# First-batch slot schedule of the attention and MoE kernel: slots for input transposes, routing logits, projections, square root and sigmoids, and the place of the route-bias add on VectorE

A Trainium2 kernel in raw Bass, reviewed for correctness before it was run.

## The reference

~~~python
import numpy as np
import jax
import jax.numpy as jnp
def _softmax(x, axis=-1):
    return jax.nn.softmax(x, axis=axis)
def _gelu(x):
    return jax.nn.gelu(x, approximate=True)
def _silu(x):
    return jax.nn.silu(x)
def _sigmoid(x):
    return jax.nn.sigmoid(x)
def _layernorm(x, axis=-1, eps=1e-05):
    m = jnp.mean(x, axis=axis, keepdims=True)
    v = jnp.var(x, axis=axis, keepdims=True)
    return (x - m) / jnp.sqrt(v + eps)
def _scatter_add(tgt, idx, src, axis=0):
    return tgt.at[idx].add(src)
def _segment_sum(src, seg, n):
    return jax.ops.segment_sum(src, seg, n)
kernel_name = 'mk_prb_d1_jaxref_r8_b3f696'
def setup_inputs(seed: int=0):
    np.random.seed(seed)
    _w = jnp.asarray
    def _L0_attn_setup():
        import jax, jax.numpy as jnp
        import numpy as np
        B, S, DM = (2, 256, 128)
        H, F = (16, 16)
        DH = DM // H
        EPS = 1e-09
        X_NORM = float(np.sqrt(np.sqrt(F)))
        X2_NORM = float(np.sqrt(F))
        def feature_map(x):
            x2 = (x[..., :, None] * x[..., None, :]).reshape(*x.shape[:-1], F * F)
            x2 = x2 / jnp.sqrt(jnp.asarray(2.0, x.dtype))
            ones = jnp.ones_like(x[..., :1])
            return jnp.concatenate([ones, x / X_NORM, x2 / X2_NORM], axis=-1)
        key = jax.random.key(seed)
        k0, k1, k2, k3, k4 = jax.random.split(key, 5)
        hidden_states = jax.random.normal(k0, (B, S, DM), dtype=jnp.float32)
        scale = 1.0 / np.sqrt(DM)
        Wq = jax.random.normal(k1, (DM, H * F), dtype=jnp.float32) * scale
        Wk = jax.random.normal(k2, (DM, H * F), dtype=jnp.float32) * scale
        Wv = jax.random.normal(k3, (DM, H * DH), dtype=jnp.float32) * scale
        Wo = jax.random.normal(k4, (H * DH, DM), dtype=jnp.float32) * scale
        return {'hidden_states': hidden_states, 'Wq': Wq, 'Wk': Wk, 'Wv': Wv, 'Wo': Wo}
    _L0_attn_in = _L0_attn_setup()
    def _L0_ffn_setup():
        import jax, jax.numpy as jnp
        import numpy as np
        H = 128
        I = 64
        E = 8
        K = 2
        SI = I * 2
        B, S = (2, 128)
        def _mlp(x, gw, uw, dw):
            return jax.nn.silu(x @ gw.T) * (x @ uw.T) @ dw.T
        key = jax.random.key(seed)
        ks = jax.random.split(key, 9)
        s = 0.02
        return {'x': jax.random.normal(ks[0], (B, S, H), jnp.float32), 'gate_w': jax.random.normal(ks[1], (E, H), jnp.float32) * s, 'lb_bias': jnp.zeros((E,), jnp.float32), 'expert_gate_w': jax.random.normal(ks[2], (E, I, H), jnp.float32) * s, 'expert_up_w': jax.random.normal(ks[3], (E, I, H), jnp.float32) * s, 'expert_down_w': jax.random.normal(ks[4], (E, H, I), jnp.float32) * s, 'shared_gate_w': jax.random.normal(ks[5], (SI, H), jnp.float32) * s, 'shared_up_w': jax.random.normal(ks[6], (SI, H), jnp.float32) * s, 'shared_down_w': jax.random.normal(ks[7], (H, SI), jnp.float32) * s}
    _L0_ffn_in = _L0_ffn_setup()
    _d = {'L0_attn_hidden_states': _L0_attn_in['hidden_states'], 'L0_attn_Wq': _L0_attn_in['Wq'], 'L0_attn_Wk': _L0_attn_in['Wk'], 'L0_attn_Wv': _L0_attn_in['Wv'], 'L0_attn_Wo': _L0_attn_in['Wo'], 'L0_ffn_gate_w': _L0_ffn_in['gate_w'], 'L0_ffn_lb_bias': _L0_ffn_in['lb_bias'], 'L0_ffn_expert_gate_w': _L0_ffn_in['expert_gate_w'], 'L0_ffn_expert_up_w': _L0_ffn_in['expert_up_w'], 'L0_ffn_expert_down_w': _L0_ffn_in['expert_down_w'], 'L0_ffn_shared_gate_w': _L0_ffn_in['shared_gate_w'], 'L0_ffn_shared_up_w': _L0_ffn_in['shared_up_w'], 'L0_ffn_shared_down_w': _L0_ffn_in['shared_down_w']}
    _x0 = _d['L0_attn_hidden_states']
    _d['L0_attn_hidden_states'] = jax.random.normal(jax.random.fold_in(jax.random.key(seed), 1), (16, 512, 128), dtype=_x0.dtype)
    del _x0
    return _d
def reference(L0_attn_hidden_states, L0_attn_Wq, L0_attn_Wk, L0_attn_Wv, L0_attn_Wo, L0_ffn_gate_w, L0_ffn_lb_bias, L0_ffn_expert_gate_w, L0_ffn_expert_up_w, L0_ffn_expert_down_w, L0_ffn_shared_gate_w, L0_ffn_shared_up_w, L0_ffn_shared_down_w):
    def _L0_attn_ref(hidden_states, Wq, Wk, Wv, Wo):
        import jax, jax.numpy as jnp
        import numpy as np
        B, S, DM = (2, 256, 128)
        H, F = (16, 16)
        DH = DM // H
        EPS = 1e-09
        X_NORM = float(np.sqrt(np.sqrt(F)))
        X2_NORM = float(np.sqrt(F))
        def feature_map(x):
            x2 = (x[..., :, None] * x[..., None, :]).reshape(*x.shape[:-1], F * F)
            x2 = x2 / jnp.sqrt(jnp.asarray(2.0, x.dtype))
            ones = jnp.ones_like(x[..., :1])
            return jnp.concatenate([ones, x / X_NORM, x2 / X2_NORM], axis=-1)
        b, s, _ = hidden_states.shape
        q = (hidden_states @ Wq).reshape(b, s, H, F).transpose(0, 2, 1, 3)
        k = (hidden_states @ Wk).reshape(b, s, H, F).transpose(0, 2, 1, 3)
        v = (hidden_states @ Wv).reshape(b, s, H, DH).transpose(0, 2, 1, 3)
        q = feature_map(q)
        k = feature_map(k)
        qk = jnp.einsum('bhsd,bhtd->bhst', q, k)
        qk = jnp.tril(qk)
        qkv = jnp.einsum('bhst,bhtv->bhsv', qk, v)
        denom = jnp.einsum('bhsd,bhsd->bhs', q, jnp.cumsum(k, axis=2))
        out = qkv / (denom[..., None] + EPS)
        out = out.transpose(0, 2, 1, 3).reshape(b, s, H * DH)
        return out @ Wo
    def _L0_ffn_ref(x, gate_w, lb_bias, expert_gate_w, expert_up_w, expert_down_w, shared_gate_w, shared_up_w, shared_down_w):
        import jax, jax.numpy as jnp
        import numpy as np
        H = 128
        I = 64
        E = 8
        K = 2
        SI = I * 2
        B, S = (2, 128)
        def _mlp(x, gw, uw, dw):
            return jax.nn.silu(x @ gw.T) * (x @ uw.T) @ dw.T
        b, s, h = x.shape
        xf = x.reshape(-1, h)
        logits = xf @ gate_w.T + lb_bias
        scores = jax.nn.sigmoid(logits.astype(jnp.float32))
        topw, topi = jax.lax.top_k(scores, K)
        topw = (topw / (topw.sum(-1, keepdims=True) + 1e-08)).astype(x.dtype)
        out = jnp.zeros_like(xf)
        for e in range(E):
            m = topi == e
            sel = m.any(axis=-1)
            cnt = m.sum()
            wmean = (topw * m).sum() / jnp.maximum(cnt, 1).astype(topw.dtype)
            y = _mlp(xf, expert_gate_w[e], expert_up_w[e], expert_down_w[e])
            out = out + jnp.where(sel[:, None], y * wmean, jnp.zeros((), x.dtype))
        out = out.reshape(b, s, h)
        out = out + _mlp(x, shared_gate_w, shared_up_w, shared_down_w)
        return out
    x = L0_attn_hidden_states
    xn = _layernorm(x, axis=-1)
    x = x + _L0_attn_ref(xn, L0_attn_Wq, L0_attn_Wk, L0_attn_Wv, L0_attn_Wo) + _L0_ffn_ref(xn, L0_ffn_gate_w, L0_ffn_lb_bias, L0_ffn_expert_gate_w, L0_ffn_expert_up_w, L0_ffn_expert_down_w, L0_ffn_shared_gate_w, L0_ffn_shared_up_w, L0_ffn_shared_down_w)
    return x
_drawn_inputs = setup_inputs
def setup_inputs(seed=0):
    import zlib
    import numpy as np
    out = dict(_drawn_inputs(seed))
    spreads = {'L0_ffn_lb_bias': (0.0, 0.8)}
    factors = {'L0_ffn_gate_w': 8.0,
     'L0_ffn_expert_gate_w': 8.0,
     'L0_ffn_expert_up_w': 8.0,
     'L0_ffn_expert_down_w': 8.0,
     'L0_ffn_shared_gate_w': 8.0,
     'L0_ffn_shared_up_w': 8.0,
     'L0_ffn_shared_down_w': 8.0}
    for name, (base, spread) in spreads.items():
        noise = np.random.default_rng([zlib.crc32(name.encode()), seed]).standard_normal(out[name].shape)
        drawn = base * np.exp(spread * noise) if base else spread * noise
        out[name] = jnp.asarray(drawn.astype(out[name].dtype))
    for name, factor in factors.items():
        out[name] = (out[name] * factor).astype(out[name].dtype)
    return out
~~~

## The kernel before

This version passed the check below.

Parts that the change does not touch are left out, as marked.

~~~python
import concourse.bass as bass
from concourse import mybir
from contextlib import ExitStack
NB, S, D = 16, 512, 128
H, F, DV = 16, 16, 8
E, I = 8, 64
P = 128
NC = S // P
NT = NB * NC
GROUP = 4
NG = H // GROUP
UNITS = GROUP + 1
SLOTS = NG * UNITS
OCT = 8
NOCT = H // OCT
TILES = E * I // P + 1
HID = TILES * P
PARTS = 3
Q_SLOTS = (0, 1, 2, 0, 1, 0)
K_SLOTS = (0, 0, 0, 1, 1, 2)
KROWS = F * len(Q_SLOTS)
VW = 32
LN_EPS, TOP_EPS, ATT_EPS = 1e-5, 1e-8, 1e-9
MASKS = 2 * GROUP + 1
PAIRS, QUADS, HALVES = NB // 2, NB // 4, 2
X_GROUPS = ((0, 1), (1, 4), (4, PAIRS))
PAIR_SLOT = (None, 2, 3, 4, 8, 9, 10, 11)
LOGIT_SLOT = (3, 5, 10, 12)
V_SLOT, PROJECT_SLOTS = 1, (6, 7, 13, 14)
ROOT_SLOT = 6
SEL_SLOT = 1
SIGMOID_SLOT = (8, 14)
POOL_CHUNKS = (1, 1, 1)
WQ, WK, WV = 0, H * F, 2 * H * F
GATE = WV + H * DV
UP = GATE + HID
WCOLS = UP + HID
def moe_attention_program(nc, x, w_in, w_v, w_o, w_down, w_route, route_bias, out):
    fp32, bf16, fp32r, i32 = mybir.dt.float32, mybir.dt.bfloat16, mybir.dt.float32r, mybir.dt.int32
    ALU, ACT, AX = mybir.AluOpType, mybir.ActivationFunctionType, mybir.AxisListType
    ctx = ExitStack()
    with ctx:
        def sb(name, shape, dt=fp32):
            return ctx.enter_context(nc.sbuf_tensor(name, shape, dt))
        def sem(name):
            return ctx.enter_context(nc.semaphore(name))
        def scratch(name, shape, dt=fp32):
            return nc.dram_tensor(name, shape, dt, kind="Internal").ap()
        sums_d = scratch("sums", [DV + 1, H, S])
        recip_d = scratch("recip", [H, S])
        sel_d = scratch("choices", [NB, E, S], bf16)
        xnT = sb("xnT", [P, NB * S])
        wts = sb("wts", [P, 2, UNITS, 1024])
        q_st = sb("q_stack", [KROWS, NOCT, OCT, S], bf16)
        k_st = sb("k_stack", [KROWS, NOCT, OCT, S], bf16)
        qk_parts = sb("qk_parts", [P, 2 * NOCT, PARTS, S], bf16)
        rest = sb("rest", [P, 2, S])
        w_hi, w_lo = sb("w_hi", [P, WCOLS], fp32r), sb("w_lo", [P, WCOLS], fp32r)
        wv_s, wo_s = sb("wv", [P, H * DV]), sb("wo", [P, D])
        wd_s = sb("wd", [P, TILES, D])
        wr_s, bias_s = sb("wr", [P, VW]), sb("route_bias_s", [P, E])
        xa_hi, xa_lo = sb("xa_hi", [P, S], fp32r), sb("xa_lo", [P, S], fp32r)
        xb_hi, xb_lo = sb("xb_hi", [P, S], fp32r), sb("xb_lo", [P, S], fp32r)
        xv = sb("xv", [P, S])
        vp = sb("v_padded", [P, NC, H, VW])
        raw = sb("raw_sums", [P, NG, S])
        w_raw = raw[:].rearrange("p g s -> p (g s)")[:, 0:WCOLS]
        num, rec, cum, att = sb("num", [P, S]), sb("rec", [P, S]), sb("cum", [P, S]), sb("att", [P, S])
        den, denr, count = sb("den", [P, S // OCT]), sb("denr", [P, S // OCT]), sb("count", [P, S // OCT])
        count_i = sb("count_i", [P, S // OCT], i32)
        ones = sb("ones", [P, S])
        sil = sb("sil", [P, 2, S])
        hid = sb("hid", [P, TILES, S])
        xres, y = sb("xres", [P, NC, D]), sb("y", [P, NC, D])
        ident = sb("ident", [P, P])
        sel = sb("sel", [P, NB, E, NC])
        selT = sb("selT", [P, QUADS, P], bf16)
        chosen = sb("chosen", [P, TILES - 1, S], bf16)
        logit = sb("logit", [P, NT, E])
        stat = sb("stat", [P, NT, 6])
        mean, var, rstd, tmp = (sb(n, [P, NT]) for n in ("mean", "var", "rstd", "tmp"))
        m1, m2, t1, sw = (sb(n, [P, NT]) for n in ("m1", "m2", "t1", "sw"))
        order = sb("order", [P, E])
        per_e, wmean = sb("per_e", [P, HALVES, 2, E]), sb("wmean", [P, 2, E])
        score, one1, one2, rt = (hid[:, n, :].rearrange("p (c e) -> p c e", e=E) for n in range(4))
        quad_logits = sil[:, 0, :]
        xn = [t[:].rearrange("p (c d) -> p c d", d=D) for t in (num, cum, rec, att)]
        ps_s = ctx.enter_context(nc.psum_tensor("ps_s", [P, 2, 1024], fp32))
        ps_av = ctx.enter_context(nc.psum_tensor("ps_av", [P, S], fp32))
        ps_x = [ctx.enter_context(nc.psum_tensor(f"ps_x{n}", [P, S], fp32)) for n in range(3)]
        (B_VT, B_G0, B_U0, B_G1, B_V, B_U1, B_G2, B_U2, B_G3, B_U3, B_G4, B_U4,
         B_Q0, B_K0, B_Q1, B_K1, B_OUT) = (ps_x[n % 3] for n in range(1, 18))
        B_G, B_U, B_P = (B_G0, B_G1, B_G2, B_G3, B_G4), (B_U0, B_U1, B_U2, B_U3, B_U4), (B_Q0, B_K0, B_Q1, B_K1)
        x_in = [sem(f"x_in{g}") for g in range(len(X_GROUPS))]
        wp_in, wp_hi, wp_split, xn_pool_step, xn_pool = (sem(n) for n in (
            "wp_in", "wp_hi", "wp_split", "xn_pool_step", "xn_pool"))
        wmean_copied, quad_ps, quad_ready = sem("wmean_copied"), sem("quad_ps"), sem("quad_ready")
        rstd_ready = sem("rstd_ready")
        w_in_sem, xt_ready, xn_ready, stats_step, rstd_step = (sem(n) for n in (
            "w_in_sem", "xt_ready", "xn_ready", "stats_step", "rstd_step"))
        biased = sem("biased")
        var_ready, sqrt_ready, xnT_ready, logits_ps, logits_ready = (sem(n) for n in (
            "var_ready", "sqrt_ready", "xnT_ready", "logits_ps", "logits_ready"))
        scores_e, route_step, per_e_ready, wmean_ps, wd_ready = (sem(n) for n in (
            "scores_e", "route_step", "per_e_ready", "wmean_ps", "wd_ready"))
        consts, const_step, w_split, w_split_hi, sel_ready = (sem(n) for n in (
            "consts", "const_step", "w_split", "w_split_hi", "sel_ready"))
        table_ready = sem("table_ready")
        turns = sem("turns")
        scores_ready = sem("scores_ready")
        squares_ready = sem("squares_ready")
        masked = sem("masked")
        av_ready = sem("av_ready")
        raw_ready = sem("raw_ready")
        selT_ps, selT_ready, sel_out, chosen_in, hid_masked = (sem(n) for n in (
            "selT_ps", "selT_ready", "sel_out", "chosen_in", "hid_masked"))
        vt_ps, cum_ready = sem("vt_ps"), sem("cum_ready")
        gate_ps, up_ps, silu_ready, hid_ready = sem("gate_ps"), sem("up_ps"), sem("silu_ready"), sem("hid_ready")
        v_ps, vp_ready = sem("v_ps"), sem("vp_ready")
        qk_ps, part0_ready, rest_ready, part1_ready, part2_ready = (sem(n) for n in (
            "qk_ps", "part0_ready", "rest_ready", "part1_ready", "part2_ready"))
        xb_hi_ready, xb_ready, xa_hi_ready, xa_ready, xv_ready = (sem(n) for n in (
            "xb_hi_ready", "xb_ready", "xa_hi_ready", "xa_ready", "xv_ready"))
        den_sum, recip_ready, num_sum, att_ready, out_ps, y_ready = (sem(n) for n in (
            "den_sum", "recip_ready", "num_sum", "att_ready", "out_ps", "y_ready"))
        stack_in = [sem(f"stack_in{o}") for o in range(NOCT)]
        STACK_DMAS = 2 * len(Q_SLOTS)
        xres_in, sums_out, num_in, den_in, recip_out, rec_in, y_out = (sem(n) for n in (
            "xres_in", "sums_out", "num_in", "den_in", "recip_out", "rec_in", "y_out"))
        block = ctx.enter_context(nc.Block())
        def batch_cols(b):
            return bass.ds(b * S, S) if not isinstance(b, int) else slice(b * S, b * S + S)
        def tile_bank(b, t):
            if isinstance(b, int) and b == 0:
                return ps_s[:, t // 2, (t % 2) * S:(t % 2 + 1) * S]
            return B_P[t][:]
        def group_of(k):
            return next(g for g, (k0, k1) in enumerate(X_GROUPS) if k0 <= k < k1)
        def normalised(b, by_pool):
            counts = [POOL_CHUNKS[group_of(a // 2)] for a in range(b + 1)]
            return sum(n if by_pool else NC - n for n in counts)
        def rows_of(t, b):
            return t[bass.ds(b, 1)].rearrange("a (c p) d -> p (a c) d", p=P)
        @block.sync
        def _(sp):
            for g, (k0, k1) in enumerate(X_GROUPS):
                sp.dma_start(xnT[:, 2 * k0 * S:2 * k1 * S].rearrange("p (k d) -> p k d", d=D),
                             x[2 * k0:2 * k1].rearrange("b (c p) d -> p (b c) d", p=P)).then_inc(x_in[g], 16)
                if g == 0:
                    sp.dma_start(w_raw[:, 0:GATE], w_in[:, 0:GATE]).then_inc(wp_in, 16)
            for dst, src in ((wr_s[:, 0:E], w_route), (bias_s[:], route_bias.partition_broadcast(P)),
                             (w_raw[:, GATE:WCOLS], w_in[:, GATE:WCOLS]), (wv_s[:], w_v), (wo_s[:], w_o),
                             (wd_s[:], w_down)):
                sp.dma_start(dst, src).then_inc(w_in_sem, 16)
            def stacks(b, o):
                if not isinstance(b, int) or b > 0:
                    sp.wait_ge(scores_ready, (b - 1) * SLOTS + 2 * UNITS * (o + 1))
                    sp.sem_inc(turns, 1)
                for n, (stack, slots) in enumerate(((q_st, Q_SLOTS), (k_st, K_SLOTS))):
                    tile = 2 * o + n
                    for part, ready in enumerate((part0_ready, part1_ready, part2_ready)):
                        sp.wait_ge(ready, b * 4 + tile + 1)
                        sp.sem_inc(turns, 1)
                        for r in range(len(slots)):
                            if slots[r] == part:
                                sp.dma_start(stack[r * F:(r + 1) * F, o], qk_parts[:, tile, part]).then_inc(stack_in[o], 16)
            def load_chosen(b):
                for half in range(2):
                    src = sel_d[bass.ds(b, 1)].rearrange("a (j t) s -> t a j s", t=2)[half]
                    sp.dma_start(chosen[half * I:(half + 1) * I],
                                 src.to_broadcast([I, TILES - 1, S])).then_inc(chosen_in, 16)
            def iteration(i, attend, experts, project):
                f, n = i - 1, i + 1
                if attend:
                    stacks(i, 1)
                if experts:
                    if not isinstance(f, int) or f > 0:
# ... lines 178 to 219 left out
        def _(pool):
# ... lines 221 to 281 left out
            for u in range(SLOTS):
                mask(0, u)
                for k in range(1, PAIRS):
                    if PAIR_SLOT[k] == u + 2:
                        normalise(k)
            with pool.Fori(1, NB) as i:
                iteration(i)
        @block.scalar
        def _(act):
# ... lines 291 to 344 left out
            def iteration(i, attend, experts, project):
                f, n = i - 1, i + 1
                first, final = (isinstance(i, int) and i == k for k in (0, NB))
                if final:
                    sums_out_of_psum(f, NG - 1)
                project_slots = PROJECT_SLOTS if first else (11, 12, 13, 14)
                for u in range(SLOTS):
                    if attend:
                        square(i, u)
                    if first:
                        for q, slot in enumerate(LOGIT_SLOT):
                            if u == slot:
                                quad_out(q)
                            if u == slot + 1:
                                logits_out(q)
                        if u in PAIR_SLOT:
                            transposed(PAIR_SLOT.index(u))
                        if u in SIGMOID_SLOT:
                            sigmoids(SIGMOID_SLOT.index(u))
                    if u == SEL_SLOT and isinstance(i, int) and i == 1:
                        act.wait_ge(selT_ps, 1)
# ... lines 366 to 369 left out
                    if u == 4 and experts and not final:
                        sums_out_of_psum(f, NG - 1)
                    if u == (V_SLOT if first else 4) and attend:
                        v_out(i)
                    if first and u == ROOT_SLOT:
                        root(2)
                    if attend and u in (9, 14, 19):
# ... lines 377 to 391 left out
                iteration(i, True, True, True)
            iteration(NB - 1, True, True, False)
            iteration(NB, False, True, False)
        @block.vector
        def _(dve):
            steps = {}
            def step(ins, s):
                steps[s.name] = steps.get(s.name, 0) + 1
                ins.then_inc(s, 1)
                dve.wait_ge(s, steps[s.name])
            def split_weights(cols, hi_sem, lo_sem):
                nc.vector.tensor_copy(w_hi[:, cols], w_raw[:, cols]).then_inc(hi_sem, 1)
                dve.wait_ge(hi_sem, 1)
                nc.vector.tensor_tensor(w_lo[:, cols], w_raw[:, cols], w_hi[:, cols].bitcast(fp32),
                                        ALU.subtract).then_inc(lo_sem, 1)
            def statistics(k):
                for c in range(k * 2 * NC, (k + 1) * 2 * NC):
                    nc.vector.bn_stats(stat[:, c, :], xnT[:, c * D:(c + 1) * D]).then_inc(stats_step, 1)
            def mean_and_rstd(g):
                r = slice(2 * NC * X_GROUPS[g][0], 2 * NC * X_GROUPS[g][1])
                dve.wait_ge(stats_step, r.stop)
                nc.vector.tensor_tensor(m1[:, r], stat[:, r, 1], stat[:, r, 4], ALU.subtract).then_inc(rstd_step, 1)
                nc.vector.tensor_tensor(m2[:, r], stat[:, r, 2], stat[:, r, 5], ALU.add).then_inc(rstd_step, 1)
                nc.vector.tensor_tensor(mean[:, r], stat[:, r, 1], stat[:, r, 4], ALU.add).then_inc(rstd_step, 1)
                steps[rstd_step.name] = steps.get(rstd_step.name, 0) + 3
                dve.wait_ge(rstd_step, steps[rstd_step.name])
                step(nc.vector.scalar_tensor_tensor(m1[:, r], m1[:, r], 0.25, m1[:, r], ALU.mult, ALU.mult), rstd_step)
                step(nc.vector.scalar_tensor_tensor(var[:, r], m2[:, r], 1.0 / D, m1[:, r], ALU.mult, ALU.add), rstd_step)
                nc.vector.tensor_scalar(var[:, r], var[:, r], LN_EPS, None, ALU.add).then_inc(var_ready, 1)
                step(nc.vector.tensor_scalar(mean[:, r], mean[:, r], 0.5, None, ALU.mult), rstd_step)
                dve.wait_ge(sqrt_ready, g + 1)
                step(nc.vector.reciprocal(rstd[:, r], tmp[:, r]), rstd_step)
                step(nc.vector.tensor_tensor(t1[:, r], rstd[:, r], rstd[:, r], ALU.mult), rstd_step)
                step(nc.vector.scalar_tensor_tensor(t1[:, r], t1[:, r], -0.5, var[:, r], ALU.mult, ALU.mult), rstd_step)
                nc.vector.scalar_tensor_tensor(rstd[:, r], t1[:, r], 1.5, rstd[:, r], ALU.add,
                                               ALU.mult).then_inc(rstd_ready, 1)
                dve.wait_ge(rstd_ready, g + 1)
            def normalise(k):
                if k >= 2:
                    dve.wait_ge(xt_ready, 2 * (k - 1))
                for b in (2 * k, 2 * k + 1):
                    for c in range(NC - POOL_CHUNKS[group_of(k)]):
                        row = b * NC + c
                        nc.vector.tensor_scalar(xn[b % 4][:, c, :], xnT[:, row * D:row * D + D], mean[:, row:row + 1],
                                                rstd[:, row:row + 1], ALU.subtract, ALU.mult).then_inc(xn_ready, 1)
            def split_x(b, hi, lo, hi_sem, lo_sem):
                nc.vector.tensor_scalar(hi[:], xnT[:, batch_cols(b)], 1.0, None, ALU.mult).then_inc(hi_sem, 1)
                dve.wait_ge(hi_sem, b + 1)
                nc.vector.tensor_tensor(lo[:], xnT[:, batch_cols(b)], hi[:].bitcast(fp32),
                                        ALU.subtract).then_inc(lo_sem, 1)
            def split_tile(b, t):
                r = rest[:, t % 2, :]
                dve.wait_ge(part0_ready, b * 4 + t + 1)
                if t >= 2:
                    dve.wait_ge(part2_ready, b * 4 + t - 1)
                elif not (isinstance(b, int) and b == 0):
                    dve.wait_ge(part2_ready, b * 4 + t - 1)
                nc.vector.tensor_tensor(r, tile_bank(b, t), qk_parts[:, t, 0, :], ALU.subtract).then_inc(rest_ready, 1)
                dve.wait_ge(rest_ready, b * 4 + t + 1)
                nc.vector.tensor_copy(qk_parts[:, t, 1, :], r).then_inc(part1_ready, 1)
                dve.wait_ge(part1_ready, b * 4 + t + 1)
                nc.vector.tensor_tensor(qk_parts[:, t, 2, :], r, qk_parts[:, t, 1, :],
                                        ALU.subtract).then_inc(part2_ready, 1)
            def hidden(b, j):
                dve.wait_ge(up_ps, b * TILES + j + 1)
                dve.wait_ge(silu_ready, b * TILES + j + 1)
                if j == 0 and not (isinstance(b, int) and b == 0):
                    dve.wait_ge(out_ps, b)
                nc.vector.tensor_tensor(hid[:, j, :], B_U[j][:], sil[:, j % 2, :], ALU.mult).then_inc(hid_ready, 1)
            def mask_hidden(b, j):
                if j == 0:
                    dve.wait_ge(chosen_in, b * 32 + 32)
                dve.wait_ge(hid_ready, b * TILES + j + 1)
                nc.vector.tensor_tensor(hid[:, j, :], hid[:, j, :], chosen[:, j, :], ALU.mult).then_inc(hid_masked, 1)
            def copy_xv(b):
                if not isinstance(b, int) or b > 0:
                    dve.wait_ge(v_ps, b)
                nc.vector.tensor_scalar(xv[:], xnT[:, batch_cols(b)], 1.0, None, ALU.mult).then_inc(xv_ready, 1)
            def add_route_bias(h):
                dve.wait_ge(logits_ready, (h + 1) * QUADS // HALVES)
                rows = slice(h * NT // HALVES, (h + 1) * NT // HALVES)
                nc.vector.tensor_tensor(logit[:, rows, :], logit[:, rows, :],
                                        bias_s[:].unsqueeze(1).to_broadcast([P, NT // HALVES, E]),
                                        ALU.add).then_inc(biased, 1)
            def routing(h):
                dve.wait_ge(scores_e, h + 1)
                dve.wait_ge(consts, 4)
                rows = slice(h * NT // HALVES, (h + 1) * NT // HALVES)
                wide = [P, NT // HALVES, E]
                o = order[:].unsqueeze(1).to_broadcast(wide)
                sc, first_one, second_one, r = (t[:, rows, :] for t in (score, one1, one2, rt))
                best1, best2, top = (t[:, rows] for t in (m1, m2, t1))
                def b3(t):
                    return t.unsqueeze(2).to_broadcast(wide)
                def best(m, one):
                    step(nc.vector.tensor_reduce(m, sc, AX.X, ALU.max), route_step)
                    step(nc.vector.tensor_tensor(r, sc, b3(m), ALU.is_equal), route_step)
                    step(nc.vector.tensor_tensor(r, r, o, ALU.mult), route_step)
                    step(nc.vector.tensor_reduce(top, r, AX.X, ALU.max), route_step)
                    step(nc.vector.tensor_tensor(one, r, b3(top), ALU.is_equal), route_step)
                best(best1, first_one)
                step(nc.vector.scalar_tensor_tensor(sc, first_one, -4.0, sc, ALU.mult, ALU.add), route_step)
                best(best2, second_one)
                step(nc.vector.tensor_tensor(r, first_one, second_one, ALU.add), route_step)
                nc.vector.tensor_scalar(
                    sel[:, h * NB // HALVES:(h + 1) * NB // HALVES].rearrange("p b e c -> p b c e"),
                    r.rearrange("p (b c) e -> p b c e", c=NC), 1.0, None, ALU.mult).then_inc(sel_ready, 1)
            def route_weights(h):
                rows = slice(h * NT // HALVES, (h + 1) * NT // HALVES)
                first_one, second_one, r = (t[:, rows, :] for t in (one1, one2, rt))
                best1, best2, total = (t[:, rows] for t in (m1, m2, sw))
                def b3(t):
                    return t.unsqueeze(2).to_broadcast([P, NT // HALVES, E])
                step(nc.vector.tensor_reduce(per_e[:, h, 1, :], r.rearrange("p c e -> p e c"), AX.X, ALU.add), route_step)
                step(nc.vector.scalar_tensor_tensor(total, best1, TOP_EPS, best2, ALU.add, ALU.add), route_step)
                step(nc.vector.reciprocal(total, total), route_step)
                step(nc.vector.tensor_tensor(best1, best1, total, ALU.mult), route_step)
                step(nc.vector.tensor_tensor(best2, best2, total, ALU.mult), route_step)
                step(nc.vector.tensor_tensor(first_one, first_one, b3(best1), ALU.mult), route_step)
                step(nc.vector.tensor_tensor(second_one, second_one, b3(best2), ALU.mult), route_step)
                step(nc.vector.tensor_tensor(r, first_one, second_one, ALU.add), route_step)
                nc.vector.tensor_reduce(per_e[:, h, 0, :], r.rearrange("p c e -> p e c"), AX.X,
                                        ALU.add).then_inc(per_e_ready, 1)
            def mean_weights():
                dve.wait_ge(wmean_ps, 1)
                nc.vector.tensor_copy(wmean[:], B_Q1[:, 0:2 * E].rearrange("p (a e) -> p a e", a=2)).then_inc(wmean_copied, 1)
                dve.wait_ge(wmean_copied, 1)
                step(nc.vector.tensor_scalar(wmean[:, 1, :], wmean[:, 1, :], 1.0, None, ALU.max), route_step)
                step(nc.vector.reciprocal(wmean[:, 1, :], wmean[:, 1, :]), route_step)
                step(nc.vector.tensor_tensor(wmean[:, 0, :], wmean[:, 0, :], wmean[:, 1, :], ALU.mult), route_step)
            def weigh_down():
                dve.wait_ge(w_in_sem, 16 * 6)
                for e in range(E):
                    r = slice(I * (e % 2), I * (e % 2) + I)
                    nc.vector.tensor_scalar(wd_s[r, e // 2, :], wd_s[r, e // 2, :], wmean[r, 0, e:e + 1], None,
                                            ALU.mult).then_inc(wd_ready, 1)
            def token_counts():
                dve.wait_ge(consts, 4)
                step(nc.vector.tensor_single_scalar(count_i[:], count_i[:], S - 1, ALU.bitwise_and), route_step)
                step(nc.vector.tensor_copy(count[:], count_i[:]), route_step)
                step(nc.vector.tensor_scalar(count[:], count[:], 1.0, None, ALU.add), route_step)
            def prepare_group(g):
                dve.wait_ge(x_in[g], 16)
                for k in range(*X_GROUPS[g]):
                    statistics(k)
                if g == 2:
                    add_route_bias(0)
                mean_and_rstd(g)
                for k in range(*X_GROUPS[g]):
                    normalise(k)
                    if g == 2 and k - X_GROUPS[2][0] < 2:
                        split_tile(1, k - X_GROUPS[2][0])
            def iteration(i, attend, experts, project):
                f, n = i - 1, i + 1
                second = isinstance(i, int) and i == 1
                if project and experts:
                    dve.wait_ge(qk_ps, n * 4)
                    split_x(n, xb_hi, xb_lo, xb_hi_ready, xb_ready)
                if experts:
                    dve.wait_ge(vt_ps, f + 1)
                    nc.vector.tensor_tensor_scan(cum[:], ones[:], B_VT[:], 0.0, ALU.mult, ALU.add).then_inc(cum_ready, 1)
                    for j in range(TILES - 1):
                        if second and j < HALVES:
                            route_weights(j)
                        hidden(f, j)
                        if j > 0:
                            mask_hidden(f, j - 1)
                    dve.wait_ge(den_in, f * 16 + 16)
                    if not isinstance(f, int) or f > 0:
                        dve.wait_ge(recip_out, f * 16)
                    nc.vector.scalar_tensor_tensor(den[:], den[:], 2 * ATT_EPS, count[:], ALU.add,
                                                   ALU.add).then_inc(den_sum, 1)
                    dve.wait_ge(den_sum, f + 1)
                    nc.vector.reciprocal(denr[:], den[:]).then_inc(recip_ready, 1)
                    hidden(f, TILES - 1)
                    mask_hidden(f, TILES - 2)
                if attend and experts:
                    dve.wait_ge(up_ps, f * TILES + TILES)
                    split_x(i, xa_hi, xa_lo, xa_hi_ready, xa_ready)
                if not experts:
                    prepare_group(2)
                    routing(0)
                    add_route_bias(1)
                    split_tile(1, 2)
                    split_tile(1, 3)
                    routing(1)
                if project and experts:
                    split_tile(n, 0)
                    if second:
                        mean_weights()
                    if second:
                        weigh_down()
                    split_tile(n, 1)
                if experts:
                    dve.wait_ge(num_in, f * 16 + 16)
                    dve.wait_ge(cum_ready, f + 1)
                    nc.vector.tensor_tensor(cum[:], num[:], cum[:], ALU.add).then_inc(num_sum, 1)
                    dve.wait_ge(num_sum, f + 1)
                    dve.wait_ge(rec_in, f * 16 + 16)
                    if not isinstance(f, int) or f > 0:
                        dve.wait_ge(out_ps, f)
                    nc.vector.tensor_tensor(att[:], cum[:], rec[:], ALU.mult).then_inc(att_ready, 1)
                if project:
                    if experts:
                        split_tile(n, 2)
                        split_tile(n, 3)
                    copy_xv(n)
                if experts:
                    dve.wait_ge(out_ps, f + 1)
                    dve.wait_ge(xres_in, f * 16 + 16)
                    if not isinstance(f, int) or f > 0:
                        dve.wait_ge(y_out, f * 16)
                    nc.vector.tensor_tensor(y[:], B_OUT[:].rearrange("p (c d) -> p c d", d=D), xres[:],
                                            ALU.add).then_inc(y_ready, 1)
            dve.wait_ge(x_in[0], 16)
            statistics(0)
            mean_and_rstd(0)
            normalise(0)
            dve.wait_ge(wp_in, 16)
            split_weights(slice(0, GATE), wp_hi, wp_split)
            dve.wait_ge(xnT_ready, 1)
            split_x(0, xb_hi, xb_lo, xb_hi_ready, xb_ready)
            copy_xv(0)
            token_counts()
            for t in range(4):
                split_tile(0, t)
            prepare_group(1)
            iteration(0, True, False, True)
            iteration(1, True, True, True)
            with dve.Fori(2, NB - 1) as i:
                iteration(i, True, True, True)
            iteration(NB - 1, True, True, False)
            iteration(NB, False, True, False)
        @block.tensor
        def _(pe):
            pe.wait_ge(consts, 4)
            def transpose_pair(k):
                if k >= 1:
                    pe.wait_ge(xnT_ready, 2 * k)
                for b in (2 * k, 2 * k + 1):
                    pe.wait_ge(xn_ready, normalised(b, False))
                    pe.wait_ge(xn_pool, normalised(b, True))
                    for c in range(NC):
                        last = nc.tensor.transpose(ps_x[b % 2][:, c * P:(c + 1) * P], xn[b % 4][:, c, :], ident[:])
                    last.then_inc(xt_ready, 1)
            def routing_logits(q):
                pe.wait_ge(xnT_ready, 4 * q + 4)
                if q == 0:
                    pe.wait_ge(w_in_sem, 16 * 6)
                else:
                    pe.wait_ge(logits_ready, q)
                for j in range(4):
                    last = nc.tensor.matmul(ps_x[2][32 * j:32 * j + VW, :], wr_s[:], xnT[:, batch_cols(4 * q + j)],
                                            start=True, stop=True)
                last.then_inc(quad_ps, 1)
            def transpose_logits(q):
                pe.wait_ge(quad_ready, q + 1)
                for c in range(NC):
                    last = nc.tensor.transpose(ps_x[2][:, c * P:(c + 1) * P], quad_logits[:, c * P:(c + 1) * P], ident[:])
                last.then_inc(logits_ps, 1)
            def three(bank, col, hi, lo, stop=True):
                nc.tensor.matmul(bank, w_hi[:, col:col + P], hi[:], start=True, stop=False)
                nc.tensor.matmul(bank, w_lo[:, col:col + P], hi[:], start=False, stop=False)
                return nc.tensor.matmul(bank, w_hi[:, col:col + P], lo[:], start=False, stop=stop)
            def project_tile(b, t):
                o, n = divmod(t, 2)
                col = (WQ, WK)[n] + o * P
                three(tile_bank(b, t), col, xb_hi, xb_lo).then_inc(qk_ps, 1)
            def scores(b, u):
                g, j = divmod(u, UNITS)
                o = g // 2
                if not (isinstance(b, int) and b == 0 and u < 2):
                    pe.wait_ge(squares_ready, b * SLOTS + u - 1)
                if u % (2 * UNITS) == 0:
                    pe.wait_ge(stack_in[o], b * (16 * STACK_DMAS) + 16 * STACK_DMAS)
                def chunk(head, key, dst):
                    h = head % OCT
                    return nc.tensor.matmul(dst, k_st[:, o, h, key * P:(key + 1) * P],
                                            q_st[:, o, h, key * P:S], start=True, stop=True)
                ps = ps_s[:, u % 2, :]
                if j < GROUP:
                    chunk(g * GROUP + j, 0, ps[:, 0:512])
                    chunk(g * GROUP + j, 1, ps[:, 512:896])
                    last = chunk(g * GROUP + j, 3, ps[:, 896:1024])
                else:
                    for jj in range(GROUP):
                        last = chunk(g * GROUP + jj, 2, ps[:, jj * 256:(jj + 1) * 256])
                last.then_inc(scores_ready, 1)
            AV = ((0, 0, 512), (1, 512, 896), (3, 896, 1024), (2, None, None))
            def weighted(b, g, n):
                key, lo, hi = AV[n]
                if n == 0:
                    pe.wait_ge(masked, b * (NG * MASKS) + (g + 1) * MASKS)
                    if not (isinstance(b, int) and b == 0 and g == 0):
                        pe.wait_ge(raw_ready, b * NG + g)
                    if g == 0:
                        pe.wait_ge(vp_ready, b + 1)
                for j in range(GROUP):
# ... lines 690 to 710 left out
            def iteration(i, attend, experts, project):
                f, n = i - 1, i + 1
                first, second, final = (isinstance(i, int) and i == k for k in (0, 1, NB))
                project_slots = PROJECT_SLOTS if first else (11, 12, 13, 14)
                if final:
                    for j in range(GROUP):
                        weighted(f, NG - 1, j)
                for u in range(SLOTS):
# ... lines 719 to 741 left out
                    if first:
                        for q, slot in enumerate(LOGIT_SLOT):
                            if u == slot:
                                if q == 0:
# ... lines 746 to 749 left out
                            if u == slot + 1:
                                transpose_logits(q)
                        if u in PAIR_SLOT:
                            if PAIR_SLOT.index(u) == X_GROUPS[2][0]:
                                pe.wait_ge(rest_ready, 4 + 1)
                            transpose_pair(PAIR_SLOT.index(u))
                    if u == (V_SLOT if first else 4) and attend:
                        if not first:
                            pe.wait_ge(silu_ready, f * TILES + 1)
# ... lines 759 to 872 left out
def kernel(**inputs):
# ... lines 874 to 879 left out
    for name, a in _layouts(inputs).items():
        a = _np.ascontiguousarray(a)
        arrays[f"in_{name}"] = a
        args.append(nc.dram_tensor(f"in_{name}", a.shape, _mybir.dt.from_np(a.dtype), kind="ExternalInput").ap())
    out = nc.dram_tensor("out", (NB, S, D), _mybir.dt.float32, kind="ExternalOutput").ap()
# ... lines 885 to 888 left out
~~~

## The change

During batch 0 the kernel also normalises and transposes the remaining input pairs, computes the routing logits and projects batch 1, all spread over the 20 score slots. The change pulls the second half of that side work forward by a slot: group 2's square root moves to slot 5, pairs 4 to 7 to slots 7 to 10, and the later logits and projections follow. The first half's bias add moves behind group 2's normalisation, so VectorE no longer waits for logits before `mean_and_rstd(2)`. The first sigmoid moves to slot 11, where its biased logits should already be waiting.

~~~diff
--- before.py
+++ after.py
@@ -23,14 +23,14 @@
 LN_EPS, TOP_EPS, ATT_EPS = 1e-5, 1e-8, 1e-9
 MASKS = 2 * GROUP + 1
 PAIRS, QUADS, HALVES = NB // 2, NB // 4, 2
 X_GROUPS = ((0, 1), (1, 4), (4, PAIRS))
-PAIR_SLOT = (None, 2, 3, 4, 8, 9, 10, 11)
-LOGIT_SLOT = (3, 5, 10, 12)
-V_SLOT, PROJECT_SLOTS = 1, (6, 7, 13, 14)
-ROOT_SLOT = 6
+PAIR_SLOT = (None, 2, 3, 4, 7, 8, 9, 10)
+LOGIT_SLOT = (3, 5, 9, 11)
+V_SLOT, PROJECT_SLOTS = 1, (6, 7, 12, 13)
+ROOT_SLOT = 5
 SEL_SLOT = 1
-SIGMOID_SLOT = (8, 14)
+SIGMOID_SLOT = (11, 13)
 POOL_CHUNKS = (1, 1, 1)
 WQ, WK, WV = 0, H * F, 2 * H * F
 GATE = WV + H * DV
 UP = GATE + HID
@@ -533,15 +533,15 @@
             def prepare_group(g):
                 dve.wait_ge(x_in[g], 16)
                 for k in range(*X_GROUPS[g]):
                     statistics(k)
-                if g == 2:
-                    add_route_bias(0)
                 mean_and_rstd(g)
                 for k in range(*X_GROUPS[g]):
                     normalise(k)
                     if g == 2 and k - X_GROUPS[2][0] < 2:
                         split_tile(1, k - X_GROUPS[2][0])
+                if g == 2:
+                    add_route_bias(0)
             def iteration(i, attend, experts, project):
                 f, n = i - 1, i + 1
                 second = isinstance(i, int) and i == 1
                 if project and experts:
~~~

## The check

The check is the build for the chip, then a run in the instruction-level simulator with its race detector on. The run must end, and the outputs must be finite and agree with the reference within bounds. The ways it can end:

A. it passes
B. a data race: two accesses to the same memory (SBUF, PSUM or DRAM) that nothing orders, a PSUM bank conflict among them
C. a semaphore race: a wait that different increments can meet, or an increment or clear that is not ordered with a wait and can change what the wait sees
D. deadlock or hang: instructions wait on each other for ever, whether the build finds the cycle, the simulator stops, or the run times out
E. NaN or inf turns up in an output or on the way
F. wrong values: finite, but they differ from the reference by more than the check allows
G. a read of memory that was never written or still holds another tile's data, or an access out of bounds
H. the build refuses the kernel: no space, an operand or instruction that the hardware rules do not allow, or a check of the builder such as low-precision accumulation
I. the chip stops the program with an error

## The review, before the run

The change alters order only. Arithmetic, shapes and increment totals stay the same, so the risks are a wait cycle, or a PSUM bank reused before its readers finish.

**Square root against bias add.** `root(2)` now runs in ACT slot 5, while `logits_out(1)` runs in slot 6. With the old VectorE order, `add_route_bias(0)` would wait for `logits_ready` 2 before `var_ready` 3, and ACT would wait for `var_ready` first, which is a cycle. The move removes it. Before `var_ready` 3, VectorE now needs only `x_in[2]` and `normalise(3)`, which waits for `xt_ready` 4 (pair 1, slot 2).

**Pool.** `PAIR_SLOT[k] == u + 2` puts `normalise(4..7)` at u = 5, 6, 7, 8. At u = 5 Pool needs the group 2 rstd, hence ACT slot 5. That slot needs `square(0, 5)` and quad 1, and neither needs a mask beyond group 0. If Pool guards buffer reuse as VectorE does, `normalise(6)` needs `xt_ready` 10 (PE slot 7) and `normalise(7)` needs 12 (slot 8). Each lies upstream of the slot that consumes the result.

**Slot 7, the tightest place.** Tile 0 of batch 1 is in `ps_x[1]`, projected in slot 6. Pair 4 writes `ps_x[0]` and `ps_x[1]` in slot 7, behind `pe.wait_ge(rest_ready, 4 + 1)`. That count comes from `split_tile(1, 0)`, which waits for `part0_ready` 5, so both readers of the bank are done. The chain closes if ACT copies tile 0 in slot 6, before `transposed(4)`. If the hidden ACT code copied one slot late, after `transposed(4)`, PE, VectorE and ACT would wait in a ring. The other ACT evacuations run in the slot of their PE producer, so a same-slot copy is the likely reading.

**VectorE after that.** `normalise(5)` needs `xt_ready` 8 (slot 4). `split_tile(1, 1)` needs `part0_ready` 6 (slot 7). `normalise(6)` and `normalise(7)` need 10 and 12. `add_route_bias(0)` then finds `logits_ready` 2 from slot 6. ACT slot 11 waits for that bias, and VectorE needs nothing from ACT beyond slot 8 to supply it.

**Second half.** `logits_out(3)` is in slot 12. `add_route_bias(1)` follows `routing(0)`, which needs the slot 11 sigmoid. The second sigmoid in slot 13 precedes tile 3's copy, and VectorE adds that bias before `split_tile(1, 2)`. No cycle.

**Logits against transposes.** Quad 2 (slot 9) needs `xnT_ready` 12, from pair 5 in slot 8. Quad 3 (slot 11) needs 16, from pair 7 in slot 10. The old distances are kept.

**`ps_x[2]`.** It carries quad 1, tile 1, then quad 2. Quad 2 must wait for `rest_ready` 6. That wait would sit in the omitted lines after `if q == 0:`. The old schedule gave no accidental ordering here, since quad 2 ran ahead of pair 6 there too, so an explicit wait must exist. The same reasoning covers `logits_ready` 2 before tile 1.

**`ps_x[0]` and `ps_x[1]` for tiles 2 and 3.** Quad 3's wait for `xnT_ready` 16 precedes slots 12 and 13 on PE.

**`qk_parts` tiles 2 and 3.** Slot 12 is still after PE's `stack_in[1]` wait at u = 10, so batch 0's stack DMAs have read them.

**Data under the moved add.** It touches `logit` rows 0 to 31. The `logits_out(2)` it may now overlap should write rows 32 to 47. `mean_and_rstd(2)` uses rows 32 to 63 of `m1`, `m2` and `t1`, and `routing(0)` uses rows 0 to 31. `normalise` guards the `xn` buffers through `xt_ready`.

**Counts.** `biased`, `xn_ready`, `rest_ready` and `route_step` keep their totals and increment order.

Least trust: the hidden ACT copy for `project_slots`, because the gap between tile 0 and pair 4 fell from two slots to one.

A 0.88, B 0.04, C 0.01, D 0.05, E 0.003, F 0.007, G 0.004, H 0.004, I 0.002

Forecast: A

## The result

The version passed the check.

## An earlier try

An earlier version of this change produced NaN or inf:

~~~text
NonfiniteError: ps_x0 has 16384 nan elements, 25%
~~~

From that version to this one:

~~~diff
--- before.py
+++ after.py
@@ -18,24 +18,24 @@
 PARTS = 3
 Q_SLOTS = (0, 1, 2, 0, 1, 0)
 K_SLOTS = (0, 0, 0, 1, 1, 2)
 KROWS = F * len(Q_SLOTS)
 VW = 32
 LN_EPS, TOP_EPS, ATT_EPS = 1e-5, 1e-8, 1e-9
 MASKS = 2 * GROUP + 1
 PAIRS, QUADS, HALVES = NB // 2, NB // 4, 2
 X_GROUPS = ((0, 1), (1, 4), (4, PAIRS))
-PAIR_SLOT = (None, 1, 2, 3, 8, 9, 10, 11)
-LOGIT_SLOT = (2, 4, 10, 12)
-V_SLOT, PROJECT_SLOTS = 0, (6, 7, 13, 14)
+PAIR_SLOT = (None, 2, 3, 4, 7, 8, 9, 10)
+LOGIT_SLOT = (3, 5, 9, 11)
+V_SLOT, PROJECT_SLOTS = 1, (6, 7, 12, 13)
 ROOT_SLOT = 5
 SEL_SLOT = 1
-SIGMOID_SLOT = (12, 14)
+SIGMOID_SLOT = (11, 13)
 POOL_CHUNKS = (1, 1, 1)
 WQ, WK, WV = 0, H * F, 2 * H * F
 GATE = WV + H * DV
 UP = GATE + HID
 WCOLS = UP + HID
 def moe_attention_program(nc, x, w_in, w_v, w_o, w_down, w_route, route_bias, out):
     fp32, bf16, fp32r, i32 = mybir.dt.float32, mybir.dt.bfloat16, mybir.dt.float32r, mybir.dt.int32
     ALU, ACT, AX = mybir.AluOpType, mybir.ActivationFunctionType, mybir.AxisListType
     ctx = ExitStack()
~~~

## Which parts matter

Each of these was run through the same check:

- the change without its part at lines 27 to 32 (from `PAIR_SLOT = (None, 2, 3, 4, 8, 9, 10, 11)`) of the kernel before: passed the check
- the change without its part at lines 537 to 538 (from `if g == 2:`) of the kernel before: deadlocked ("DeadlockException: Deadlock detected! / simulate(): machine quiescent with 16 timeline(s) still parked — deadlock: /   core 0 I-111: parked on SemWait { wait: SyncWait { sync_type: semaphore, id: 135, ant_name: Some("scores_ready"), wait_mode: sem_ge_imm, wait_value: Some(10), wait_reg: None }, receive_overhead_ns: 0 }")
- the change without its part at lines 544 to 544 (from `def iteration(i, attend, experts, project):`) of the kernel before: deadlocked ("DeadlockException: Deadlock detected! / simulate(): machine quiescent with 43 timeline(s) still parked — deadlock: /   core 0 I-137: parked on SemWait { wait: SyncWait { sync_type: semaphore, id: 135, ant_name: Some("scores_ready"), wait_mode: sem_ge_imm, wait_value: Some(20), wait_reg: None }, receive_overhead_ns: 0 }")

## Why

**Square root against bias add.** The base was safe by order inside one slot. At `ROOT_SLOT = 6` with `LOGIT_SLOT[1] = 5`, ACT reached `logits_out(1)` in slot 6, and `root(2)` stands further down in that same slot. With the square root in slot 5, it comes before `logits_out(1)`.

The run that kept the early add, with the new lines still in place, shows what this costs. In VectorE's code, `add_route_bias(0)`, which waits for `logits_ready` 2, then stands before `mean_and_rstd(2)`, which publishes `var_ready`. In ACT's code, `root(2)` in slot 5 stands before `logits_out(1)` in slot 6. VectorE waits for ACT's slot 6, and ACT in slot 5 waits for VectorE's later increment. The body of `root` is left out, so its wait on `var_ready` is inferred.

That run deadlocked. The printed wait, `scores_ready` 10, equals `(b - 1) * SLOTS + 2 * UNITS * (o + 1)` for b = 1, o = 0. If each `square` adds one, ACT stopped in slot 5 gives at most 6. PE's `b * SLOTS + u - 1` then allows u up to 7, so `scores_ready` reaches at most 8. The reported wait is a victim of the ring, not a member.

**The add must still come before `routing(0)`.** Without the new lines, `biased` is first raised by `add_route_bias(1)`. That call stands after `routing(0)`, which waits for `scores_e` 1. ACT's first sigmoid stands before its `scores_e` increment and presumably waits for `biased` 1. VectorE waits for ACT, and ACT waits for a VectorE line that is never reached. The run deadlocked at `scores_ready` 20, the same formula for o = 1.

**The move alone is harmless.** With the old slots and the moved add, the kernel passed.

**Lower limit on pair slots.** In the printed loop Pool calls `normalise(k)` for pairs 1 to 7 only `if PAIR_SLOT[k] == u + 2`, with u from 0, so none of these pairs may use a slot below 2. The earlier try gave pair 1 slot 1, so in this loop Pool never normalises it.

For batch 2, PE waits for `xn_pool` 3. With pair 0 supplying 2, the increments of pair 2 can meet that wait, although they fill `xn[0]` and `xn[1]`. Batch 2 reads `xn[2]`, which is `rec`. VectorE writes the first three chunks, and the last, left to Pool, had not been written when PE read it; `ps_x[b % 2]` is `ps_x[0]`.

One 128 × 128 chunk is 16384 elements, a quarter of the bank: exactly the printed `ps_x0 has 16384 nan elements, 25%`. This version returns pairs 1 to 3 to slots 2 to 4 and puts pairs 4 to 7 at 7 to 10, so u runs over 0, 1, 2 and 5 to 8. The earlier try also had `V_SLOT = 0`; no run separates that, but `B_V` is `ps_x[2]`.

**`ps_x[1]` between tile 0 and pair 4.** Tile 0 of batch 1 is projected in slot 6 and pair 4 is transposed in slot 7. `pe.wait_ge(rest_ready, 4 + 1)` holds PE until `split_tile(1, 0)` has read the bank, and that split first waits for `part0_ready` 5. A semaphore, not the slot distance, orders the reuse; that ACT's copy comes early enough to avoid a ring is shown only by the pass.

**Not settled.** ACT's copy of tile 0 and the guards of `ps_x[2]` around tile 1 lie in lines left out; only the pass vouches for them. Pair 4 in slot 6 was not run, nor was a square root in slot 4. Which moved constants matter to speed is not shown; with all of them put back together the kernel passed.

## On a chip

The pass shows order and values in the simulator, not that the earlier slots save time; nothing shown measures that. The Trainium skill's PSUM page says that two engines touching one bank and quadrant at once raise an error instead of stalling, so on a chip the reuse of the `ps_x` banks rests on the same semaphore waits.

## The review in hindsight

The forecast was right, and the deciding step was the first one: "With the old VectorE order, `add_route_bias(0)` would wait for `logits_ready` 2 before `var_ready` 3, and ACT would wait for `var_ready` first, which is a cycle." The run with the early add kept deadlocked, as that step predicts.

The Pool paragraph also did the sum that the earlier try fails: it matched `PAIR_SLOT[k] == u + 2` to u = 5, 6, 7, 8. It did not state the general limit that no pair slot may be below 2. That was not needed here, since pairs 1 to 3 did not move.

The place it trusted least, ACT's copy of tile 0 before pair 4, held. The review inferred the wait for quad 2 on `rest_ready` 6 from the old schedule and said so; no run above isolates that wait.

## What to carry to other kernels

When work moves between slots of a static schedule, list for each engine what stands before and after it in code: here, moving the square root one slot ahead of the logits copy made a ring while VectorE's wait for the logits stood before the increment that the square root waits for. Check every loop that finds its work by comparing a slot constant with an offset, because a value outside the loop's range drops the work without any complaint. A counting wait may then be met by the next item's increments, so the fault can show as unwritten data and not as a hang. The semaphore named in a deadlock message may belong to a bystander.
